# A change to a kernel

A Trainium2 kernel in raw Bass. Each change is traced through the code before it is run; then its result is given, and at the end why.

## The inputs

From the reference program:

~~~python
kernel_name = 'mk_seq_postln_d1_jaxref_r8_513749'
_drawn_inputs = setup_inputs
def setup_inputs(seed: int=0):
    np.random.seed(seed)
    _w = jnp.asarray
    def _L0_attn_setup():
        import jax, jax.numpy as jnp
        import numpy as np
        import math
        FEATURE_DIM = 128
        NUM_HEADS = 16
        HEAD_SIZE = FEATURE_DIM // NUM_HEADS
        key = jax.random.key(seed)
        ks = jax.random.split(key, 5)
        B, T, C = (4, 256, FEATURE_DIM)
        scale = 1.0 / math.sqrt(C)
        x = jax.random.normal(ks[0], (B, T, C), dtype=jnp.float32)
        W_qkv = jax.random.uniform(ks[1], (3 * C, C), jnp.float32, -scale, scale)
        b_qkv = jax.random.uniform(ks[2], (3 * C,), jnp.float32, -scale, scale)
        W_out = jax.random.uniform(ks[3], (C, C), jnp.float32, -scale, scale)
        b_out = jax.random.uniform(ks[4], (C,), jnp.float32, -scale, scale)
        return {'x': x, 'W_qkv': W_qkv, 'b_qkv': b_qkv, 'W_out': W_out, 'b_out': b_out}
    _L0_attn_in = _L0_attn_setup()
    def _L0_ffn_setup():
        import jax, jax.numpy as jnp
        import numpy as np
        NUM_EXPERTS = 8
        TOP_K = 2
        ROUTE_SCALE = 1.0
        DIM = 128
        HID = 128
        B, S = (2, 512)
        key = jax.random.key(seed)
        ks = jax.random.split(key, 9)
        sc = 0.05
        return {'x': jax.random.normal(ks[0], (B, S, DIM), dtype=jnp.float32), 'gate_w': jax.random.normal(ks[1], (NUM_EXPERTS, DIM), dtype=jnp.float32) * sc, 'w1': jax.random.normal(ks[2], (NUM_EXPERTS, HID, DIM), dtype=jnp.float32) * sc, 'w2': jax.random.normal(ks[3], (NUM_EXPERTS, DIM, HID), dtype=jnp.float32) * sc, 'w3': jax.random.normal(ks[4], (NUM_EXPERTS, HID, DIM), dtype=jnp.float32) * sc, 'sw1': jax.random.normal(ks[5], (HID, DIM), dtype=jnp.float32) * sc, 'sw2': jax.random.normal(ks[6], (DIM, HID), dtype=jnp.float32) * sc, 'sw3': jax.random.normal(ks[7], (HID, DIM), dtype=jnp.float32) * sc, 'expert_bias': jnp.zeros((NUM_EXPERTS,), dtype=jnp.float32)}
    _L0_ffn_in = _L0_ffn_setup()
    _d = {'L0_attn_x': _L0_attn_in['x'], 'L0_attn_W_qkv': _L0_attn_in['W_qkv'], 'L0_attn_b_qkv': _L0_attn_in['b_qkv'], 'L0_attn_W_out': _L0_attn_in['W_out'], 'L0_attn_b_out': _L0_attn_in['b_out'], 'L0_ffn_gate_w': _L0_ffn_in['gate_w'], 'L0_ffn_w1': _L0_ffn_in['w1'], 'L0_ffn_w2': _L0_ffn_in['w2'], 'L0_ffn_w3': _L0_ffn_in['w3'], 'L0_ffn_sw1': _L0_ffn_in['sw1'], 'L0_ffn_sw2': _L0_ffn_in['sw2'], 'L0_ffn_sw3': _L0_ffn_in['sw3'], 'L0_ffn_expert_bias': _L0_ffn_in['expert_bias']}
    _x0 = _d['L0_attn_x']
    _d['L0_attn_x'] = jax.random.normal(jax.random.fold_in(jax.random.key(seed), 1), (32, 256, 128), dtype=_x0.dtype)
    del _x0
    return _d
def setup_inputs(seed=0):
    import zlib
    import numpy as np
    out = dict(_drawn_inputs(seed))
    spreads = {'L0_ffn_expert_bias': (0.0, 0.31)}
    factors = {'L0_ffn_gate_w': 2.791}
    for name, (base, spread) in spreads.items():
        noise = np.random.default_rng([zlib.crc32(name.encode()), seed]).standard_normal(out[name].shape)
        drawn = base * np.exp(spread * noise) if base else spread * noise
        out[name] = jnp.asarray(drawn.astype(out[name].dtype))
    for name, factor in factors.items():
        out[name] = (out[name] * factor).astype(out[name].dtype)
    return out
~~~

## The kernel

This version passes the check below. Parts that the changes do not touch are left out, as marked.

~~~python
from contextlib import ExitStack
import numpy as np
import concourse.bass as bass
from concourse import mybir
ALU = mybir.AluOpType
ACT = mybir.ActivationFunctionType
AX_X = mybir.AxisListType.X
F32 = mybir.dt.float32
BF16 = mybir.dt.bfloat16
F32R = mybir.dt.float32r
P = 128
RING = 4
PARTS = 3
QPART = (0, 0, 0, 1, 1, 2)
KPART = (0, 1, 2, 0, 1, 0)
TWO_ONES = float(np.array([0x3F803F80], np.uint32).view(np.float32)[0])
HALF = 64
class Batch:
    def __init__(self, i, c, batches):
        self.i, self.c = i, c
        self.n = i * RING + c
        self.ring = c % RING
        self.looped = not isinstance(i, int)
        self.live = self.looped or 0 <= c < batches
    def later(self, k):
        assert not self.looped or self.c >= k
        return self.c >= k
    def count(self, per, more):
        assert per * self.c + more >= 0
        return self.i * (RING * per) + (per * self.c + more)
    def lap(self, per, more):
        return self.i * per + (per * (self.c // RING) + more)
def attention_moe_layer(nc, x, xT, wqT, wkT, wvT, bq, bk, bv, woT, bo, gateT, ebias, rank, w1T, w3T, w2T, out):
    C, N = xT.shape
    B = 32
    T = N // B
    NT = T // P
    D = 8
    H = C // D
    E = gateT.shape[1]
    NE = E + 1
    TILES = N // P
    SCALE = float(D) ** -0.5
    EPS = 1e-5
    G = 512
    GT = G // P
    GROUPS = N // G
    NC = len(QPART)
    ROWS = NC * D
    PAIRS = H // 2
    assert C == P and H == 16 and NT == 2 and ROWS + 2 <= HALF
    with ExitStack() as ctx:
        def sb(name, shape, dt=F32):
            return ctx.enter_context(nc.sbuf_tensor(name, shape, dt))
        def sem(name):
            return ctx.enter_context(nc.semaphore(name))
        q_parts_dram = nc.dram_tensor("q_parts_dram", [RING, H, D, NC, T], BF16, kind="Internal").ap()
        k_parts_dram = nc.dram_tensor("k_parts_dram", [RING, H, D, NC, T], BF16, kind="Internal").ap()
        x1_dram = nc.dram_tensor("x1_dram", [TILES, P, C], F32, kind="Internal").ap()
        route_dram = nc.dram_tensor("route_dram", [TILES, E, P], F32, kind="Internal").ap()
        wq_sb, wk_sb, wv_sb, wo_sb = (sb(n, [P, C]) for n in ("wq_sb", "wk_sb", "wv_sb", "wo_sb"))
        bq_sb, bk_sb, bqs = sb("bq_sb", [P, 1]), sb("bk_sb", [P, 1]), sb("bqs", [P, 1])
        bv_sb = sb("bv_sb", [P, 1])
        bo_sb = sb("bo_sb", [P, C])
        gate_sb = sb("gate_sb", [P, E])
        ebias_sb, rank_sb = sb("ebias_sb", [P, E]), sb("rank_sb", [P, E])
        w_hi, w_lo = ([sb(f"{part}_{n}", [P, NE, P], F32R) for n in ("w1", "w3", "w2")] for part in ("hi", "lo"))
        ident, ident_bf = sb("ident", [P, P]), sb("ident_bf", [P, P], BF16)
        minus_half, ones = sb("minus_half", [P, GT]), sb("ones", [P, NT, 2, PAIRS])
        x1T = sb("x1T", [P, N])
        logits = sb("logits", [P, TILES, E])
        xT_sb = [sb(f"xT_sb{r}", [P, T]) for r in range(RING)]
        x_sb = [sb(f"x_sb{r}", [P, NT, C]) for r in range(2)]
        q_stack = [sb(f"q_stack{r}", [P, PAIRS, T], BF16) for r in range(RING)]
        k_stack = [sb(f"k_stack{r}", [P, PAIRS, T], BF16) for r in range(RING)]
        v_aug = [sb(f"v_aug{r}", [P, 2 * NT, 2, 4, 32]) for r in range(RING)]
        negmax = [sb(f"negmax{r}", [P, NT, H]) for r in range(2)]
        qf, kf, rq, rk = (sb(n, [P, T]) for n in ("qf", "kf", "rq", "rk"))
# ... lines 79 to 85 stand in the diff
        attc = sb("attc", [P, T])
        x_bo = sb("x_bo", [P, NT, C])
        res = sb("res", [P, NT, C])
        stats, mv = sb("stats", [P, NT, 6]), sb("mv", [P, NT, 2])
# ... lines 90 to 104 stand in the diff
        max_in = [sem(f"max_in{r}") for r in range(RING)]
        v_set = sem("v_set")
        max_mm, max_red = sem("max_mm"), sem("max_red")
        max_hi_set, max_lo_set, max_T, max_rows_set = sem("max_hi_set"), sem("max_lo_set"), sem("max_T"), sem("max_rows_set")
        score_mm, exp_done = sem("score_mm"), sem("exp_done")
        av_mm, att_sb = sem("av_mm"), sem("att_sb")
        tok_T, recip_set, att_norm = sem("tok_T"), sem("recip_set"), sem("att_norm")
        back_T, attc_set = sem("back_T"), sem("attc_set")
        y_mm, xbo_set, res_set = sem("y_mm"), sem("xbo_set"), sem("res_set")
# ... lines 114 to 128 stand in the diff
        DVE_SCORES, DVE_FIRST, DVE_SECOND, DVE_WEIGHTS = (-2, 4), (-2, 10), (-1, 4), (-1, 10)
        ACT_ROUTE = 4
        assert EARLY // NT <= B - 7
        FIRST, LOOPS = 3, (B - 8) // RING
        def slots(engine, body):
            for s in range(-4, FIRST):
                body(Slot(0, s))
# ... lines 136 to 153 stand in the diff
        w2_whole = v_aug[0][:].rearrange("p j u g c -> p (j u g c)").rearrange("p (n c) -> p n c", c=P)
        x_hi, x_lo = ([sb(f"x_{part}{r}", [P, G], F32R) for r in range(2)] for part in ("hi", "lo"))
        hs_hi, hs_lo = ([sb(f"hs_{part}{r}", [P, G], F32R) for r in range(DEPTH)] for part in ("hi", "lo"))
        w_stage = [x1T[:, m * NE * P:(m + 1) * NE * P].rearrange("p (n c) -> p n c", n=NE) for m in range(3)]
        best = sb("best", [P, TILES])
        stats2, mv2 = sb("stats2", [P, GT, 6]), sb("mv2", [P, GT, 2])
        var_eps2, rstd2 = sb("var_eps2", [P, GT]), sb("rstd2", [P, GT])
        up1_ps, up3_ps, down_ps = banks[0:3], banks[3:6], banks[6:8]
        exp_logits, route_step, weights_T, weightsT_set = (sem(n) for n in ("exp_logits", "route_step", "weights_T", "weightsT_set"))
        route_out = [sem(f"route_out{n}") for n in range(2)]
        weight_in, x1_in = [sem(f"weight_in{e}") for e in range(E)], [sem(f"x1_in{r}") for r in range(2)]
        w2_in, w_hi_set, w_lo_set, x_hi_set, x_lo_set = (sem(n) for n in ("w2_in", "w_hi_set", "w_lo_set", "x_hi_set", "x_lo_set"))
        gated_set, up_mm, act_set, hid_set, square_set, hids_set, down_mm = (
            sem(n) for n in ("gated_set", "up_mm", "act_set", "hid_set", "square_set", "hids_set", "down_mm"))
        hs_hi_set, hs_lo_dve, hs_lo_pool = sem("hs_hi_set"), sem("hs_lo_dve"), sem("hs_lo_pool")
        outT_set, out_T, res2_set, stats2_set, mv2_set, eps2_set, rstd2_set, y_set, y_out = (
            sem(n) for n in ("outT_set", "out_T", "res2_set", "stats2_set", "mv2_set", "eps2_set", "rstd2_set",
# ... lines 171 to 210 left out
        def _(sp):
            sp.dma_start(wq_sb[:], wqT).then_inc(w_in, 16)
            def load(b):
# ... lines 214 to 225 left out
            def slot(t):
# ... lines 227 to 266 left out
                if b.live:
                    sp.wait_ge(split_step, b.count(6, 6))
                    for part in range(PARTS):
                        first, count = QPART.index(part), QPART.count(part)
# ... lines 271 to 301 left out
        def _(pool):
# ... lines 303 to 309 left out
            pool.tensor_copy(ident_bf[:], ident[:]).then_inc(consts_set, 1)
            def split_x(g, r):
                pool.wait_ge(x_hi_set, g + 1)
                pool.tensor_tensor(x_lo[r][:], x1T[:, bass.ds(g * G, G)], x_hi[r][:], ALU.subtract).then_inc(x_lo_set, 1)
            def slot(t):
# ... lines 315 to 317 left out
                if b.live:
                    negated = negmax[b.ring % 2][:].rearrange("p i (u g) -> p i u g", u=2)
                    two = max_two[b.ring % 2]
                    pool.wait_ge(max_red, b.count(H, H))
# ... lines 322 to 326 left out
                b = t.norm
                if b.live:
# ... lines 329 to 331 left out
                    if b.later(1):
                        pool.wait_ge(x1_T, b.count(1, 0))
                        pool.wait_ge(x1_kept, b.count(16, 0))
                b = t.tail
                if b.live:
                    if b.c == 0 and not b.looped:
                        pool.wait_ge(c_in, 16 * 8)
                    pool.wait_ge(x_in[b.ring], b.lap(16, 16))
                    if b.later(1):
                        pool.wait_ge(res_set, b.count(1, 0))
                    pool.tensor_tensor(x_bo[:], x_sb[b.ring % 2][:], bo_sb[:].unsqueeze(1).to_broadcast([P, NT, C]), ALU.add).then_inc(xbo_set, 1)
                b = t.norm
                if b.live:
# ... lines 345 to 352 stand in the diff
                    for full, rest, parts in ((qf, rq, q_parts[b.ring % 2]), (kf, rk, k_parts[b.ring % 2])):
                        pool.tensor_tensor(rest[:], full[:], parts[:, 0, :], ALU.subtract).then_inc(split_step, 1)
                        pool.tensor_tensor(parts[:, 1, :], full[:], parts[:, 0, :], ALU.subtract).then_inc(split_step, 1)
                    pool.wait_ge(split_step, b.count(6, 2))
                    pool.tensor_tensor(q_parts[b.ring % 2][:, 2, :], rq[:], q_parts[b.ring % 2][:, 1, :], ALU.subtract).then_inc(split_step, 1)
                    pool.wait_ge(split_step, b.count(6, 4))
                    pool.tensor_tensor(k_parts[b.ring % 2][:, 2, :], rk[:], k_parts[b.ring % 2][:, 1, :], ALU.subtract).then_inc(split_step, 1)
                    if b.c == RING and not b.looped:
# ... lines 361 to 366 stand in the diff
                n, g = (n, g) if n >= 0 else (n + NE, g - 1)
                pool.tensor_tensor(hs_lo[n % DEPTH][:], (hid_s if n else hid)[n % DEPTH], hs_hi[n % DEPTH][:], ALU.subtract).then_inc(hs_lo_pool, 1)
            def group(g, r):
                for n in range(NE):
                    if n:
# ... lines 372 to 374 left out
                        pool.wait_ge(square_set, g * E + n)
                        pool.tensor_tensor(hid_s[n % DEPTH], hid[n % DEPTH], weight2_b[n - 1],
# ... lines 377 to 392 left out
        def _(act_e):
            def split_x(g, r):
                if not isinstance(g, int) or g:
                    act_e.wait_ge(up_mm, (g - 1) * (2 * NE))
                nc.scalar.activation(x_hi[r][:], x1T[:, bass.ds(g * G, G)], ACT.Copy).then_inc(x_hi_set, 1)
            def load_constants():
                for dst, src in ((wo_sb, woT), (bo_sb, bo.to_broadcast([P, C])),
                                 (gate_sb, gateT), (ebias_sb, ebias.to_broadcast([P, E])), (rank_sb, rank.to_broadcast([P, E])),
                                 (w_stage[0], w1T), (w_stage[1], w3T), (w_stage[2], w2T)):
                    act_e.dma_start(dst[:], src).then_inc(c_in, 16)
                for head in range(H):
                    half, u, hh = head // 8, head // 4 % 2, head % 4
                    row = half * 64 + hh * 2 * D + u * D
                    act_e.dma_start(bv_sb[row:row + D, :], bv[0, 0:1, head * D:head * D + D].rearrange("o d -> d o")).then_inc(bv_in, 16)
            def slot(t):
                if not t.soft.looped and t.soft.c == B:
                    act_e.wait_ge(x1T_kept, G // T)
                    split_x(0, 0)
                if not t.soft.looped and t.soft.c == B + 1:
                    act_e.wait_ge(av_mm, 4 * B)
                    act_e.dma_start(w2_whole, w2T[:, 0:w2_whole.shape[1]]).then_inc(w2_in, 16)
                for h in range(H):
# ... lines 415 to 423 stand in the diff
                    b = t.tail
                    if b.live and h == ACT_ATT:
                        act_e.wait_ge(av_mm, b.count(4, 4))
                        if b.later(1):
                            act_e.wait_ge(tok_T, b.count(1, 0))
                        nc.scalar.activation(attT[:], av_ps[:].rearrange("p (a t) -> p a t", a=2), ACT.Copy).then_inc(att_sb, 1)
                    if b.live and h == ACT_ATTC:
                        act_e.wait_ge(back_T, b.count(1, 1))
                        if b.c == 0 and not b.looped:
# ... lines 433 to 446 stand in the diff
                        if b.later(RING):
                            act_e.wait_ge(av_mm, b.count(4, 4 * (1 - RING)))
                        elif not b.later(1):
                            act_e.wait_ge(v_clear, 2 * RING)
# ... lines 451 to 473 stand in the diff
                        act_e.wait_ge(c_in, 16 * 8)
                        for m in range(3):
                            nc.scalar.activation(w_hi[m][:], w_stage[m], ACT.Copy).then_inc(w_hi_set, 1)
            slots(act_e, slot)
            act_e.wait_ge(logits_set, B)
            nc.scalar.activation(scores[:, EARLY:TILES, :], logits[:, EARLY:TILES, :], ACT.Exp, scale=-1.0).then_inc(exp_logits, 1)
            def drain(g, r):
# ... lines 481 to 483 left out
                nc.scalar.activation(outT[:], down_ps[r][:], ACT.Copy).then_inc(outT_set, 1)
            def square(g, e):
                act_e.wait_ge(weight_in[e], g * 16 + 16)
                if past(g, 1):
                    act_e.wait_ge(hids_set, g * E + (e - E + 1))
                nc.scalar.activation(weight2_b[e], weight_b[e], ACT.Square).then_inc(square_set, 1)
            def high_part(g, n):
# ... lines 491 to 496 left out
                nc.scalar.activation(hs_hi[n % DEPTH][:], (hid_s if n % NE else hid)[n % DEPTH], ACT.Copy).then_inc(hs_hi_set, 1)
            act_e.wait_ge(x1T_kept, B)
            def group(g, r):
                for n in range(NE):
                    if n:
                        act_e.wait_ge(gated_set, g * E + n)
# ... lines 503 to 506 left out
                    nc.scalar.activation(act[n % DEPTH], gated[n % DEPTH] if n else up1_ps[0][:], ACT.Silu).then_inc(act_set, 1)
                    if n < E:
# ... lines 509 to 517 left out
            for n in range(HI_LAG):
                if (n - HI_LAG) % NE in SPLIT:
                    high_part(GROUPS, n - HI_LAG)
# ... lines 521 to 553 stand in the diff
                    pe.wait_ge(exp_done, b.count(H, 4 * quad + 4))
                if quad == 0 and j == 0:
                    pe.wait_ge(v_set, b.count(2, 2))
                    if b.later(1):
# ... lines 558 to 564 stand in the diff
                pe.matmul(ps[:], w_hi[m][:, n, :], hi[:], start=start, stop=False)
                pe.matmul(ps[:], w_lo[m][:, n, :], hi[:], start=False, stop=False)
                return pe.matmul(ps[:], w_hi[m][:, n, :], lo[:], start=False, stop=stop)
# ... lines 568 to 574 left out
            def routing_by_tile(ps, first, last, n):
                pe.wait_ge(route_step, n * ROUTE_STEPS)
                for c in range(first, last):
                    mm = pe.transpose(ps[:, c * P:(c + 1) * P], weights[:, CHUNK * c:CHUNK * (c + 1), :].rearrange("p a e -> p (a e)"), ident[:])
                mm.then_inc(weights_T, 1)
            def slot(t):
                if not t.soft.looped and t.soft.c == B:
                    pe.wait_ge(max_red, H * B)
                    routing_by_tile(max_ps[2], 0, CHUNKS - 1, 1)
                if not t.soft.looped and t.soft.c == B + 1:
                    pe.wait_ge(w_lo_set, 3)
                    pe.wait_ge(exp_done, H * B)
                    pe.wait_ge(att_sb, B)
# ... lines 588 to 687 stand in the diff
                    pe.wait_ge(res2_set, g - 1)
                if n % NE in WHOLE:
                    if n % NE:
# ... lines 691 to 699 left out
            def by_tokens(g, r):
                pe.wait_ge(outT_set, g)
                for i in range(GT):
                    mm = pe.transpose(down_ps[r][:, i * P:(i + 1) * P], outT[:, i * P:(i + 1) * P], ident[:])
                mm.then_inc(out_T, 1)
# ... lines 705 to 721 left out
        def _(dve):
# ... lines 723 to 760 left out
            def routing_to_sbuf(ps, first, last, n):
                dve.wait_ge(weights_T, n)
                nc.vector.tensor_copy(weightsT[:, first:last, :], ps[:, first * P:last * P].rearrange("p (c t) -> p c t", t=P)).then_inc(weightsT_set, 1)
            def slot(t):
                if not t.soft.looped and t.soft.c == B:
                    routing_to_sbuf(max_ps[2], 0, CHUNKS - 1, 1)
                for h in range(H):
                    if not t.soft.looped and (t.soft.c - B, h) == DVE_SCORES:
                        dve.wait_ge(c_in, 16 * 8)
                        dve.wait_ge(exp_logits, 1)
                        dve.wait_ge(score_mm, H * (B - 2))
                        biased_scores(0, EARLY)
                    if not t.soft.looped and (t.soft.c - B, h) == DVE_FIRST:
                        first_choice(0, EARLY)
                    if not t.soft.looped and (t.soft.c - B, h) == DVE_SECOND:
                        second_choice(0, EARLY)
                    if not t.soft.looped and (t.soft.c - B, h) == DVE_WEIGHTS:
                        weights_of_both(0, EARLY)
                    if t.norm.live and h == DVE_AGGR:
                        dve.wait_ge(stats_set, t.norm.count(NT, NT))
                    b = t.maxi
                    if b.live:
                        dve.wait_ge(max_mm, b.count(H, h + 1))
# ... lines 784 to 792 stand in the diff
                        dve.wait_ge(mv_set, b.count(NT, NT))
# ... lines 794 to 803 stand in the diff
                        if b.later(1):
                            prev = Batch(b.i, b.c - 1, B)
                            dve.wait_ge(max_in[prev.ring], prev.lap(32, 32))
                        nc.vector.tensor_copy(max_rows[:], max_rows_ps).then_inc(max_rows_set, 1)
# ... lines 808 to 829 stand in the diff
                e = n - 1
                dve.wait_ge(up_mm, g * (2 * NE) + (2 * n + 1))
                if past(g, 1) or n > DEPTH:
                    dve.wait_ge(act_set, done(g, n - DEPTH))
                dve.wait_ge(weight_in[e], g * 16 + 16)
                nc.vector.tensor_tensor(gated[n % DEPTH], up1_ps[n % DEPTH][:], weight_b[e], ALU.mult).then_inc(gated_set, 1)
            def hidden(g, n):
# ... lines 837 to 840 left out
                elif n > DEPTH or past(g, 1):
# ... lines 842 to 848 left out
            def stats_of(g, r):
# ... lines 850 to 856 left out
                nc.vector.tensor_tensor(res2[:], down_ps[r][:].rearrange("p (i c) -> p i c", i=GT), x1_sb[r][:], ALU.add).then_inc(res2_set, 1)
                dve.wait_ge(res2_set, g)
                for i in range(GT):
                    nc.vector.bn_stats(stats2[:, i, :], res2[:, i, :]).then_inc(stats2_set, 1)
            def aggregate(g):
# ... lines 862 to 866 left out
                nc.vector.tensor_scalar(var_eps2[:], mv2[:, :, 1], EPS, None, ALU.add).then_inc(eps2_set, 1)
            def norm(g):
# ... lines 869 to 912 left out
def kernel(**inputs):
# ... lines 914 to 917 left out
    C = x.shape[-1]
    D, P_ = 8, 128
    H = C // D
    E = a["L0_ffn_gate_w"].shape[0]
# ... lines 922 to 953 left out
~~~

## The check

Each version is built for the chip and then run in the instruction-level simulator with its race detector on. The run must end, and the outputs must be finite and agree with the reference within bounds. A version can fail by a data race, a semaphore race, a deadlock, NaN or inf, wrong values, a read of memory that it has not written, or a refusal by the build. The simulator fills memory that was never written with NaN and refuses most reads of bytes that still belong to an earlier tile.

## Change 1, to the kernel above

~~~diff
--- before.py
+++ after.py
@@ -79,7 +79,7 @@
         q_parts, k_parts = ([sb(f"{n}{r}", [P, PARTS, T], BF16) for r in range(2)] for n in ("q_parts", "k_parts"))
         max_two = [sb(f"max_two{r}", [P, NT, 2, 2, PAIRS], BF16) for r in range(2)]
         max_rows = sb("max_rows", [2 * H, T], BF16)
-        probs = [sb(f"probs{r}", [P, NT, T]) for r in range(8)]
+        probs = [sb(f"probs{r}", [P, NT, T]) for r in range(H)]
         attT = sb("attT", [P, 2, T])
         recip_sum = sb("recip_sum", [P, 8 * NT, 2])
         att_tok = sb("att_tok", [P, 8 * NT, 2, D])
@@ -90,15 +90,15 @@
         var_eps, rstd = sb("var_eps", [P, NT]), sb("rstd", [P, NT])
         x1_new, x1T_new = sb("x1_new", [P, NT, C]), sb("x1T_new", [P, T])
         banks = [ctx.enter_context(nc.psum_tensor(f"bank{n}", [P, 512], F32)) for n in range(8)]
-        max_ps, score_ps, av_ps = banks[0:3], banks[3:5], banks[5]
-        misc_act, misc_dve = banks[6], banks[7]
-        max_rows_ps = misc_dve[0:2 * H, T:2 * T].bitcast(BF16)[:, 0:T]
+        max_ps, score_ps, av_ps, misc = banks[0:3], banks[3:6], banks[6], banks[7]
+        max_rows_ps = misc[0:2 * H, 0:T].bitcast(BF16)[:, 0:T]
+        gate_ps = misc[:, T:T + NT * E].rearrange("p (i e) -> p i e", i=NT)
         wv_in, bv_in = sem("wv_in"), sem("bv_in")
         w_in, xT_in, x_in = sem("w_in"), [sem(f"xT_in{r}") for r in range(RING)], [sem(f"x_in{r}") for r in range(RING)]
         c_in = sem("c_in")
         k_ones, v_clear, consts_set = sem("k_ones"), sem("v_clear"), sem("consts_set")
         bqs_set = sem("bqs_set")
-        qk_mm, v_mm = sem("qk_mm"), sem("v_mm")
+        q_mm, k_mm, v_mm = sem("q_mm"), sem("k_mm"), sem("v_mm")
         qk_f = sem("qk_f")
         split_step, parts_out = sem("split_step"), sem("parts_out")
         stack_in = [sem(f"stack_in{r}") for r in range(RING)]
@@ -114,15 +114,15 @@
         stats_set, mv_set, eps_set, rstd_set = sem("stats_set"), sem("mv_set"), sem("eps_set"), sem("rstd_set")
         x1_set, x1_kept, x1_T, x1T_set, x1T_kept = (sem(n) for n in ("x1_set", "x1_kept", "x1_T", "x1T_set", "x1T_kept"))
         gate_mm, logits_set = sem("gate_mm"), sem("logits_set")
-        MAX_BANK = [h % 3 for h in range(H - 1)] + [1]
-        MAX_BACK = [next(d for d in range(1, H) if MAX_BANK[(h - d) % H] == MAX_BANK[h]) for h in range(H)]
+        BANK = [h % 3 for h in range(H - 1)] + [1]
+        BACK = [next(d for d in range(1, H) if BANK[(h - d) % H] == BANK[h]) for h in range(H)]
         class Slot:
             def __init__(self, i, s):
-                self.load, self.proj, self.stack, self.maxi, self.neg, self.soft, self.tail, self.norm = (
-                    Batch(i, s + k, B) for k in (5, 4, 3, 2, 1, 0, -1, -2))
-        PE_MAX, PE_V, PE_X1T, PE_TOK, PE_QK, PE_GATE, PE_BACK, PE_Y = 1, 5, 6, 8, 7, 11, 12, 15
-        DVE_AGGR, DVE_MAX, DVE_TOK, DVE_GATE, DVE_RES = 1, 2, 9, 12, 15
-        ACT_ATT, ACT_X1T, ACT_V, ACT_Q, ACT_K, ACT_ATTC = 2, 6, 6, 8, 9, 13
+                self.load, self.proj, self.stack, self.maxi, self.neg, self.soft, self.tail, self.norm, self.gated = (
+                    Batch(i, s + k, B) for k in (5, 4, 3, 2, 1, 0, -1, -2, -3))
+        PE_Y, PE_MAX, PE_V, PE_Q, PE_K, PE_TOK, PE_X1T, PE_BACK = range(PAIRS)
+        DVE_RES, DVE_AGGR, DVE_MAX, DVE_TOK = 1, 2, 3, 11
+        ACT_ATT, ACT_V, ACT_Q, ACT_K, ACT_X1T, ACT_ATTC = 4, 5, 7, 9, 13, 15
         CHUNK = P // E
         CHUNKS = TILES // CHUNK
         EARLY = (CHUNKS - 1) * CHUNK
@@ -136,18 +136,18 @@
             with engine.Fori(0, LOOPS) as i:
                 for s in range(FIRST, FIRST + RING):
                     body(Slot(i, s))
-            for s in range(FIRST + RING * LOOPS, B + 2):
+            for s in range(FIRST + RING * LOOPS, B + 3):
                 body(Slot(0, s))
         DEPTH = 3
         LAG, HID_LAG, LO_LAG, HI_LAG, POOL_LAG = 4, 1, 3, 1, 1
         places = [stack[:].rearrange("p h t -> p (h t)").bitcast(F32)[:, n * G:(n + 1) * G]
                   for stack in q_stack + k_stack for n in range(PAIRS * T // 2 // G)]
-        places += [sb(f"place{n}", [P, G])[:] for n in range(16)]
+        places += [sb(f"place{n}", [P, G])[:] for n in range(8)]
         def take(count):
             return [places.pop(0) for _ in range(count)]
         scores, biased, equal, weights, first_sel = (v.rearrange("p (a e) -> p a e", e=E) for v in take(5))
         gated, act, hid, hid_s = (take(DEPTH) for _ in range(4))
-        weight_b, weight2_b = [v[:].rearrange("p j t -> p (j t)") for v in probs], take(E)
+        weight_b, weight2_b = ([v[:].rearrange("p j t -> p (j t)") for v in probs[n:n + E]] for n in (0, E))
         weightsT, outT, y_sb, res2 = take(4)
         weightsT, y_sb, res2 = (v.rearrange("p (a c) -> p a c", c=P) for v in (weightsT, y_sb, res2))
         x1_sb = [v.rearrange("p (a c) -> p a c", c=P) for v in take(2)]
@@ -345,8 +345,6 @@
                     for i in range(NT):
                         pool.tensor_scalar(x1_new[:, i, :], res[:, i, :], mv[:, i, 0:1], rstd[:, i:i + 1],
                                            ALU.subtract, ALU.mult).then_inc(x1_set, 1)
-                    pool.wait_ge(x1T_set, b.count(1, 1))
-                    pool.tensor_copy(x1T[:, bass.ds(b.n * T, T)], x1T_new[:]).then_inc(x1T_kept, 1)
                 b = t.proj
                 if b.live:
                     pool.wait_ge(qk_f, b.count(4, 4))
@@ -361,6 +359,10 @@
                         for m in range(3):
                             pool.wait_ge(w_hi_set, m + 1)
                             pool.tensor_tensor(w_lo[m][:], w_stage[m], w_hi[m][:], ALU.subtract).then_inc(w_lo_set, 1)
+                b = t.norm
+                if b.live:
+                    pool.wait_ge(x1T_set, b.count(1, 1))
+                    pool.tensor_copy(x1T[:, bass.ds(b.n * T, T)], x1T_new[:]).then_inc(x1T_kept, 1)
             slots(pool, slot)
             def low_part(g, n):
                 pool.wait_ge(hs_hi_set, split_done(g, n))
@@ -415,9 +417,9 @@
                     b = t.soft
                     if b.live:
                         act_e.wait_ge(score_mm, b.count(H, h + 1))
-                        if h % 4 == 0 and b.later(1) or h >= 8 and h % 4 == 0:
-                            act_e.wait_ge(av_mm, b.count(4, h // 4 - 1))
-                        nc.scalar.activation(probs[h % 8][:], score_ps[h % 2][:].rearrange("p (j t) -> p j t", j=NT), ACT.Exp).then_inc(exp_done, 1)
+                        if h % 4 == 0 and b.later(1):
+                            act_e.wait_ge(av_mm, b.count(4, h // 4 - 3))
+                        nc.scalar.activation(probs[h][:], score_ps[BANK[h]][:].rearrange("p (j t) -> p j t", j=NT), ACT.Exp).then_inc(exp_done, 1)
                     if not b.looped and b.c == B - 3 and h == ACT_ROUTE:
                         act_e.wait_ge(logits_set, EARLY // NT)
                         nc.scalar.activation(scores[:, 0:EARLY, :], logits[:, 0:EARLY, :], ACT.Exp, scale=-1.0).then_inc(exp_logits, 1)
@@ -433,14 +435,14 @@
                             act_e.wait_ge(bv_in, 16 * H)
                         if b.later(1):
                             act_e.wait_ge(y_mm, b.count(1, 0))
-                        nc.scalar.activation(attc[:], misc_act[:, 0:T], ACT.Identity, bias=bv_sb[:, 0:1]).then_inc(attc_set, 1)
+                        nc.scalar.activation(attc[:], misc[:, 0:T], ACT.Identity, bias=bv_sb[:, 0:1]).then_inc(attc_set, 1)
                     b = t.norm
                     if b.live and h == ACT_X1T:
                         act_e.wait_ge(x1_T, b.count(1, 1))
                         if b.later(1):
                             act_e.wait_ge(gate_mm, b.count(1, 0))
                             act_e.wait_ge(x1T_kept, b.count(1, 0))
-                        nc.scalar.activation(x1T_new[:], misc_act[:, 0:T], ACT.Copy).then_inc(x1T_set, 1)
+                        nc.scalar.activation(x1T_new[:], misc[:, 0:T], ACT.Copy).then_inc(x1T_set, 1)
                     b = t.stack
                     if b.live and h == ACT_V:
                         act_e.wait_ge(v_mm, b.count(1, 1))
@@ -451,23 +453,24 @@
                         for u in range(2):
                             nc.scalar.activation(
                                 v_aug[b.ring][:, :, u, :, D * u:D * u + D],
-                                misc_dve[:, 0:T].rearrange("p (a u g d) -> p a u g d", u=2, g=4, d=D)[:, :, u], ACT.Copy).then_inc(v_set, 1)
+                                misc[:, 0:T].rearrange("p (a u g d) -> p a u g d", u=2, g=4, d=D)[:, :, u], ACT.Copy).then_inc(v_set, 1)
                     b = t.proj
                     if b.live and h == ACT_Q:
                         if b.c == 0 and not b.looped:
                             act_e.wait_ge(w_in, 16 * 4)
                             nc.scalar.activation(bqs[:], bq_sb[:], ACT.Copy, scale=SCALE).then_inc(bqs_set, 1)
                             act_e.wait_ge(bqs_set, 1)
-                        act_e.wait_ge(qk_mm, b.count(1, 1))
+                        act_e.wait_ge(q_mm, b.count(1, 1))
                         if b.later(1):
                             act_e.wait_ge(split_step, b.count(6, 0))
                         if b.later(2):
                             act_e.wait_ge(parts_out, b.count(96, -96))
-                        nc.scalar.activation(qf[:], misc_act[:, 0:T], ACT.Identity, bias=bqs[:, 0:1], scale=SCALE).then_inc(qk_f, 1)
-                        nc.scalar.activation(q_parts[b.ring % 2][:, 0, :], misc_act[:, 0:T], ACT.Identity, bias=bqs[:, 0:1], scale=SCALE).then_inc(qk_f, 1)
+                        nc.scalar.activation(qf[:], misc[:, 0:T], ACT.Identity, bias=bqs[:, 0:1], scale=SCALE).then_inc(qk_f, 1)
+                        nc.scalar.activation(q_parts[b.ring % 2][:, 0, :], misc[:, 0:T], ACT.Identity, bias=bqs[:, 0:1], scale=SCALE).then_inc(qk_f, 1)
                     if b.live and h == ACT_K:
-                        nc.scalar.activation(kf[:], misc_act[:, T:2 * T], ACT.Identity, bias=bk_sb[:, 0:1]).then_inc(qk_f, 1)
-                        nc.scalar.activation(k_parts[b.ring % 2][:, 0, :], misc_act[:, T:2 * T], ACT.Identity, bias=bk_sb[:, 0:1]).then_inc(qk_f, 1)
+                        act_e.wait_ge(k_mm, b.count(1, 1))
+                        nc.scalar.activation(kf[:], misc[:, 0:T], ACT.Identity, bias=bk_sb[:, 0:1]).then_inc(qk_f, 1)
+                        nc.scalar.activation(k_parts[b.ring % 2][:, 0, :], misc[:, 0:T], ACT.Identity, bias=bk_sb[:, 0:1]).then_inc(qk_f, 1)
                         if b.c == 0 and not b.looped:
                             load_constants()
                     if b.live and h == 12 and b.c == RING and not b.looped:
@@ -521,33 +524,29 @@
             drain(GROUPS, 1)
         @block.tensor
         def _(pe):
-            def both_scores(shifted, ahead, h):
+            def shifted_scores(b, h, j):
+                if j == 0 and h == 0:
+                    pe.wait_ge(max_in[b.ring], b.lap(32, 32))
+                    if b.c == 0 and not b.looped:
+                        pe.wait_ge(c_in, 16 * 8)
+                if j == 0 and (b.later(1) or h >= BACK[h]):
+                    pe.wait_ge(exp_done, b.count(H, h + 1 - BACK[h]))
+                first, last = HALF * (h % 2), HALF * (h % 2) + ROWS + 2
+                mm = pe.matmul(score_ps[BANK[h]][:, j * T:(j + 1) * T], k_stack[b.ring][first:last, h // 2, j * P:(j + 1) * P],
+                               q_stack[b.ring][first:last, h // 2, :], start=True, stop=True)
+                if j == NT - 1:
+                    mm.then_inc(score_mm, 1)
+            def row_maxima_scores(b, h, i):
+                if i == 0 and h == 0:
+                    pe.wait_ge(stack_in[b.ring], b.lap(64, 64))
+                if i == 0 and (b.later(1) or h >= BACK[h]):
+                    pe.wait_ge(max_red, b.count(H, h + 1 - BACK[h]))
                 other = 1 - h % 2
-                if shifted.live:
-                    if h == 0:
-                        pe.wait_ge(max_in[shifted.ring], shifted.lap(32, 32))
-                        if shifted.c == 0 and not shifted.looped:
-                            pe.wait_ge(c_in, 16 * 8)
-                    if shifted.later(1) or h >= 2:
-                        pe.wait_ge(exp_done, shifted.count(H, h - 1))
-                if ahead.live:
-                    if h == 0:
-                        pe.wait_ge(stack_in[ahead.ring], ahead.lap(64, 64))
-                    if ahead.later(1) or h >= MAX_BACK[h]:
-                        pe.wait_ge(max_red, ahead.count(H, h + 1 - MAX_BACK[h]))
-                for n in range(NT):
-                    if shifted.live:
-                        first, last = HALF * (h % 2), HALF * (h % 2) + ROWS + 2
-                        mm = pe.matmul(score_ps[h % 2][:, n * T:(n + 1) * T], k_stack[shifted.ring][first:last, h // 2, n * P:(n + 1) * P],
-                                       q_stack[shifted.ring][first:last, h // 2, :], start=True, stop=True)
-                        if n == NT - 1:
-                            mm.then_inc(score_mm, 1)
-                    if ahead.live:
-                        first, last = HALF * other, HALF * other + ROWS
-                        mm = pe.matmul(max_ps[MAX_BANK[h]][:, n * T:(n + 1) * T], q_stack[ahead.ring][first:last, h // 2, n * P:(n + 1) * P],
-                                       k_stack[ahead.ring][first:last, h // 2, :], start=True, stop=True)
-                        if n == NT - 1:
-                            mm.then_inc(max_mm, 1)
+                first, last = HALF * other, HALF * other + ROWS
+                mm = pe.matmul(max_ps[BANK[h]][:, i * T:(i + 1) * T], q_stack[b.ring][first:last, h // 2, i * P:(i + 1) * P],
+                               k_stack[b.ring][first:last, h // 2, :], start=True, stop=True)
+                if i == NT - 1:
+                    mm.then_inc(max_mm, 1)
             def values(b, quad, j):
                 half, u = quad // 2, quad % 2
                 if j == 0:
@@ -558,7 +557,7 @@
                         pe.wait_ge(att_sb, b.count(1, 0))
                 for hh in range(4):
                     mm = pe.matmul(av_ps[32 * hh:32 * hh + 32, half * T:(half + 1) * T], v_aug[b.ring][:, 2 * j + half, u, hh, :],
-                                   probs[4 * (quad % 2) + hh][:, j, :], start=(u == 0 and j == 0), stop=(u == 1 and j == 1))
+                                   probs[4 * quad + hh][:, j, :], start=(u == 0 and j == 0), stop=(u == 1 and j == 1))
                 if j == 1:
                     mm.then_inc(av_mm, 1)
             def product(ps, m, n, hi, lo, start=True, stop=True):
@@ -588,100 +587,106 @@
                     pe.wait_ge(weightsT_set, 1)
                     for n in range(EARLY_UPS):
                         up(0, n, 0)
-                for h in range(H):
-                    if t.maxi.live or t.soft.live:
-                        both_scores(t.soft, t.maxi, h)
+                for p in range(PAIRS):
+                    for h in (2 * p, 2 * p + 1):
+                        for n in range(NT):
+                            if t.soft.live:
+                                shifted_scores(t.soft, h, n)
+                            if t.maxi.live:
+                                row_maxima_scores(t.maxi, h, n)
+                    if t.soft.live and p >= 3:
+                        values(t.soft, (p - 3) // 2, (p - 3) % 2)
+                    if t.tail.live and p == 0:
+                        values(t.tail, 2, 1)
+                    if t.tail.live and p == 1:
+                        values(t.tail, 3, 0)
+                        values(t.tail, 3, 1)
+                    b = t.gated
+                    if b.live and p == PE_Y:
+                        pe.wait_ge(x1T_set, b.count(1, 1))
+                        if t.norm.live:
+                            pe.wait_ge(attc_set, t.norm.count(1, 1))
+                        for i in range(NT):
+                            mm = pe.matmul(gate_ps[:, i, :], x1T_new[:, i * P:(i + 1) * P], gate_sb[:], start=True, stop=True)
+                        mm.then_inc(gate_mm, 1)
+                    b = t.norm
+                    if b.live and p == PE_Y:
+                        pe.wait_ge(attc_set, b.count(1, 1))
+                        for i in range(NT):
+                            mm = pe.matmul(misc[:, i * P:(i + 1) * P], attc[:, i * P:(i + 1) * P], wo_sb[:], start=True, stop=True)
+                        mm.then_inc(y_mm, 1)
                     b = t.neg
-                    if b.live and h == PE_MAX:
+                    if b.live and p == PE_MAX:
                         pe.wait_ge(max_lo_set, b.count(1, 1))
-                        if t.tail.live and t.tail.later(1):
-                            pe.wait_ge(res_set, t.tail.count(1, 0))
+                        if t.norm.live:
+                            pe.wait_ge(res_set, t.norm.count(1, 1))
+                        elif t.stack.live:
+                            pe.wait_ge(qk_f, t.stack.count(4, 4))
                         if b.c == 0 and not b.looped:
                             pe.wait_ge(consts_set, 5)
                         for i in range(NT):
                             mm = pe.transpose(max_rows_ps[:, i * P:(i + 1) * P],
                                               max_two[b.ring % 2][:, i].rearrange("p u m g -> p (u m g)"), ident_bf[:])
                         mm.then_inc(max_T, 1)
-                    if t.tail.live and h in (1, 2):
-                        values(t.tail, 3, h - 1)
-                    if t.soft.live and h >= 5 and (h - 5) % 4 < 2:
-                        values(t.soft, (h - 5) // 4, (h - 5) % 4)
                     b = t.stack
-                    if b.live and h == PE_V:
+                    if b.live and p == PE_V:
                         if b.c == 0 and not b.looped:
                             pe.wait_ge(wv_in, 16)
                         pe.wait_ge(xT_in[b.ring], b.lap(16, 16))
                         if t.neg.live:
                             pe.wait_ge(max_rows_set, t.neg.count(1, 1))
-                        elif b.later(1):
-                            pe.wait_ge(v_set, b.count(2, 0))
+                        else:
+                            pe.wait_ge(qk_f, b.count(4, 4))
                         for i in range(NT):
-                            mm = pe.matmul(misc_dve[:, i * P:(i + 1) * P], xT_sb[b.ring][:, i * P:(i + 1) * P], wv_sb[:], start=True, stop=True)
+                            mm = pe.matmul(misc[:, i * P:(i + 1) * P], xT_sb[b.ring][:, i * P:(i + 1) * P], wv_sb[:], start=True, stop=True)
                         mm.then_inc(v_mm, 1)
-                    b = t.norm
-                    if b.live and h == PE_X1T:
-                        pe.wait_ge(x1_set, b.count(2, 2))
-                        pe.wait_ge(attc_set, b.count(1, 1))
-                        for i in range(NT):
-                            mm = pe.transpose(misc_act[:, i * P:(i + 1) * P], x1_new[:, i, :], ident[:])
-                        mm.then_inc(x1_T, 1)
-                    b = t.tail
-                    if b.live and h == PE_TOK:
-                        pe.wait_ge(att_sb, b.count(1, 1))
-                        if t.neg.live:
-                            pe.wait_ge(max_rows_set, t.neg.count(1, 1))
+                    b = t.proj
+                    if b.live and p == PE_Q:
+                        if b.c == 0 and not b.looped:
+                            pe.wait_ge(w_in, 16 * 4)
+                        pe.wait_ge(xT_in[b.ring], b.lap(16, 16))
                         if t.stack.live:
                             pe.wait_ge(v_set, t.stack.count(2, 2))
-                        if t.norm.live:
+                        pe.matmul(misc[:, 0:T], wq_sb[:], xT_sb[b.ring][:], start=True, stop=True).then_inc(q_mm, 1)
+                    if b.live and p == PE_K:
+                        pe.wait_ge(qk_f, b.count(4, 2))
+                        pe.matmul(misc[:, 0:T], wk_sb[:], xT_sb[b.ring][:], start=True, stop=True).then_inc(k_mm, 1)
+                    b = t.tail
+                    if b.live and p == PE_TOK:
+                        pe.wait_ge(att_sb, b.count(1, 1))
+                        if t.proj.live:
+                            pe.wait_ge(qk_f, t.proj.count(4, 4))
+                        elif t.stack.live:
+                            pe.wait_ge(v_set, t.stack.count(2, 2))
+                        elif t.neg.live:
+                            pe.wait_ge(max_rows_set, t.neg.count(1, 1))
+                        elif t.norm.live:
                             pe.wait_ge(res_set, t.norm.count(1, 1))
                         for i in range(NT):
                             for half in range(2):
-                                mm = pe.transpose(misc_dve[:, (2 * i + half) * P:(2 * i + half + 1) * P],
+                                mm = pe.transpose(misc[:, (2 * i + half) * P:(2 * i + half + 1) * P],
                                                   attT[:, half, i * P:(i + 1) * P], ident[:])
                         mm.then_inc(tok_T, 1)
-                    b = t.proj
-                    if b.live and h == PE_QK:
-                        if b.c == 0 and not b.looped:
-                            pe.wait_ge(w_in, 16 * 4)
-                        pe.wait_ge(xT_in[b.ring], b.lap(16, 16))
-                        if b.later(1):
-                            pe.wait_ge(qk_f, b.count(4, 0))
-                        if t.tail.live and t.tail.later(1):
-                            pe.wait_ge(attc_set, t.tail.count(1, 0))
-                        if t.norm.live:
-                            pe.wait_ge(x1T_set, t.norm.count(1, 1))
-                        pe.matmul(misc_act[:, 0:T], wq_sb[:], xT_sb[b.ring][:], start=True, stop=True)
-                        pe.matmul(misc_act[:, T:2 * T], wk_sb[:], xT_sb[b.ring][:], start=True, stop=True).then_inc(qk_mm, 1)
                     b = t.norm
-                    if b.live and h == PE_GATE:
-                        pe.wait_ge(x1T_set, b.count(1, 1))
+                    if b.live and p == PE_X1T:
+                        pe.wait_ge(x1_set, b.count(2, 2))
                         if t.tail.live:
                             pe.wait_ge(att_norm, t.tail.count(1, 1))
-                        pe.wait_ge(res_set, b.count(1, 1))
                         for i in range(NT):
-                            mm = pe.matmul(misc_dve[:, i * E:(i + 1) * E], x1T_new[:, i * P:(i + 1) * P], gate_sb[:], start=True, stop=True)
-                        mm.then_inc(gate_mm, 1)
+                            mm = pe.transpose(misc[:, i * P:(i + 1) * P], x1_new[:, i, :], ident[:])
+                        mm.then_inc(x1_T, 1)
                     b = t.tail
-                    if b.live and h == PE_BACK:
+                    if b.live and p == PE_BACK:
                         pe.wait_ge(att_norm, b.count(1, 1))
-                        if t.proj.live:
-                            pe.wait_ge(qk_f, t.proj.count(4, 4))
                         if t.norm.live:
                             pe.wait_ge(x1T_set, t.norm.count(1, 1))
                         for i in range(NT):
-                            mm = pe.transpose(misc_act[:, i * P:(i + 1) * P],
+                            mm = pe.transpose(misc[:, i * P:(i + 1) * P],
                                               att_tok[:, 8 * i:8 * i + 8].rearrange("p a u d -> p (a u d)"), ident[:])
                         mm.then_inc(back_T, 1)
-                    if b.live and h == PE_Y:
-                        pe.wait_ge(attc_set, b.count(1, 1))
-                        pe.wait_ge(att_norm, b.count(1, 1))
-                        if t.norm.live:
-                            pe.wait_ge(logits_set, t.norm.count(1, 1))
-                        for i in range(NT):
-                            mm = pe.matmul(misc_dve[:, i * P:(i + 1) * P], attc[:, i * P:(i + 1) * P], wo_sb[:], start=True, stop=True)
-                        mm.then_inc(y_mm, 1)
             slots(pe, slot)
             pe.wait_ge(w2_in, 16)
+            pe.wait_ge(logits_set, B)
             pe.wait_ge(x1T_kept, B)
             def down(g, n, r):
                 if n == 0 and past(g, 2):
@@ -784,9 +789,24 @@
                         if h == 0 and b.later(2):
                             dve.wait_ge(max_lo_set, b.count(1, -1))
                         column = PAIRS * (1 - h % 2) + h // 2
-                        nc.vector.tensor_reduce(negmax[b.ring % 2][:, :, column], max_ps[MAX_BANK[h]][:].rearrange("p (i s) -> p i s", i=NT),
+                        nc.vector.tensor_reduce(negmax[b.ring % 2][:, :, column], max_ps[BANK[h]][:].rearrange("p (i s) -> p i s", i=NT),
                                                 AX_X, ALU.max, negate=True).then_inc(max_red, 1)
+                    b = t.gated
+                    if b.live and h == DVE_RES:
+                        dve.wait_ge(gate_mm, b.count(1, 1))
+                        if t.norm.live:
+                            dve.wait_ge(y_mm, t.norm.count(1, 1))
+                        nc.vector.tensor_copy(logits[:, bass.ds(b.n * NT, NT), :], gate_ps).then_inc(logits_set, 1)
                     b = t.norm
+                    if b.live and h == DVE_RES:
+                        dve.wait_ge(y_mm, b.count(1, 1))
+                        dve.wait_ge(xbo_set, b.count(1, 1))
+                        if b.later(1):
+                            dve.wait_ge(x1_set, b.count(2, 0))
+                        nc.vector.tensor_tensor(res[:], misc[:, 0:T].rearrange("p (i c) -> p i c", i=NT), x_bo[:], ALU.add).then_inc(res_set, 1)
+                        dve.wait_ge(res_set, b.count(1, 1))
+                        for i in range(NT):
+                            nc.vector.bn_stats(stats[:, i, :], res[:, i, :]).then_inc(stats_set, 1)
                     if b.live and h == DVE_AGGR:
                         for i in range(NT):
                             nc.vector.bn_aggr(mv[:, i, :], stats[:, i, :]).then_inc(mv_set, 1)
@@ -794,10 +814,6 @@
                         if b.later(1):
                             dve.wait_ge(rstd_set, b.count(1, 0))
                         nc.vector.tensor_scalar(var_eps[:], mv[:, :, 1], EPS, None, ALU.add).then_inc(eps_set, 1)
-                    if b.live and h == DVE_GATE:
-                        dve.wait_ge(gate_mm, b.count(1, 1))
-                        nc.vector.tensor_copy(logits[:, bass.ds(b.n * NT, NT), :],
-                                              misc_dve[:, 0:NT * E].rearrange("p (i e) -> p i e", i=NT)).then_inc(logits_set, 1)
                     b = t.neg
                     if b.live and h == DVE_MAX:
                         dve.wait_ge(max_T, b.count(1, 1))
@@ -808,22 +824,13 @@
                     b = t.tail
                     if b.live and h == DVE_TOK:
                         dve.wait_ge(tok_T, b.count(1, 1))
-                        v = misc_dve[:].rearrange("p (a w) -> p a w", w=32)
+                        v = misc[:].rearrange("p (a w) -> p a w", w=32)
                         nc.vector.reciprocal(recip_sum[:], v[:, :, 2 * D:2 * D + 2]).then_inc(recip_set, 1)
                         dve.wait_ge(recip_set, b.count(1, 1))
                         if b.later(1):
                             dve.wait_ge(back_T, b.count(1, 0))
                         nc.vector.tensor_tensor(att_tok[:], v[:, :, 0:2 * D].rearrange("p a (u d) -> p a u d", u=2),
                                                 recip_sum[:].unsqueeze(3).to_broadcast([P, 8 * NT, 2, D]), ALU.mult).then_inc(att_norm, 1)
-                    if b.live and h == DVE_RES:
-                        dve.wait_ge(y_mm, b.count(1, 1))
-                        dve.wait_ge(xbo_set, b.count(1, 1))
-                        if t.norm.live:
-                            dve.wait_ge(x1_set, t.norm.count(2, 2))
-                        nc.vector.tensor_tensor(res[:], misc_dve[:, 0:T].rearrange("p (i c) -> p i c", i=NT), x_bo[:], ALU.add).then_inc(res_set, 1)
-                        dve.wait_ge(res_set, b.count(1, 1))
-                        for i in range(NT):
-                            nc.vector.bn_stats(stats[:, i, :], res[:, i, :]).then_inc(stats_set, 1)
             slots(dve, slot)
             dve.wait_ge(x1T_kept, B)
             def weigh(g, n):
~~~

### Trace

1. Hunks in order.
 - `probs` grows from 8 to 16 tiles.
 - Banks become `score_ps` 3:6, `av_ps` 6, `misc` 7, with `gate_ps` in `misc` columns 256:272. `qk_mm` becomes `q_mm` and `k_mm`.
 - `Slot` gains `gated` (s-3), and the PE, DVE and ACT positions change, `DVE_TOK` from 9 to 11 among them.
 - One more slot runs, and `places` has 8 own tiles instead of 16. `weight_b` and `weight2_b` become `probs[0:8]` and `probs[8:16]`.
 - Pool: the `x1T_kept` copy moves behind the proj work.
 - ACT: exp uses three banks and 16 probs, and its reads move to `misc`.
 - PE: the slot runs by pairs with new waits, and `logits_set` B is waited for after the slots.
 - DVE: the gate copy and the residual move to h=1 of `gated` and `norm`.

2. Space and places. `probs` adds 8 x 2 KiB and `places` drops 8 x 2 KiB, so the sum is unchanged. The stacks give 8 x 2 = 16 places, plus 8 own, so 24. The takes are 5 + 12 + 4 + 2 = 23. This fits.

3. `probs` reuse. At h=0, 4, 8 and 12 ACT waits for `av_mm` at 4c-3 up to 4c, which are quads 0 to 3 of the previous batch. Quad 2 j=1 and quad 3 of `tail` are issued at p=0 and p=1. The `values` waits `exp_done` 4*quad+4 match `probs[4 * quad + hh]`. Every overwrite is ordered.

4. Does one slot deadlock? In a middle slot:
 - Gate and y at p=0 need `attc_set` of the last slot.
 - `PE_MAX` p=1 needs `res_set` (DVE h=1). V at p=2 needs `max_rows_set` (DVE h=3, heads 2 and 3 already issued).
 - Q at p=3 needs `v_set` (ACT h=5, heads 4 and 5 issued at p=2). K at p=4 needs `qk_f` 4c+2 (ACT h=7).
 - TOK at p=5 needs `qk_f` 4c+4 (ACT h=9). X1T at p=6 needs `att_norm` (DVE h=11, whose `max_mm` comes from p=5).
 - BACK at p=7 needs `x1T_set` (ACT h=13, head 13 issued at p=6). `ACT_ATTC` at h=15 needs `back_T`.

 `BACK[15]` is 2, so head 15 needs exp of head 13, which precedes X1T on ACT. No cycle appears.

5. Is bank 7 shared without order? Each writer waits for the reader before it: `res_set`, `max_rows_set`, `v_set`, `qk_f`, `att_norm`, `x1T_set`, `attc_set`. `gate_ps` is read by DVE after `dve.wait_ge(y_mm, t.norm.count(1, 1))`, and before the residual on the same FIFO queue, so `res_set` covers it.
 - First trips: in slot -3 V waits for `qk_f` of batch 0. In slot -1 `PE_MAX` takes the `t.stack.live` branch.
 - Last trips: TOK in slot 28 uses `v_set`, in 29 and 30 `max_rows_set`, and in 31 and 32 `res_set`.
 - Gate of batch 31 runs in slot 34 after `x1T_set` 32, and `pe.wait_ge(logits_set, B)` guards later use of the bank.

6. Do `start=True` matmuls in one bank harm each other? The Trainium skill says first_mm clears the bank's bits, not its data. Gate and y are each single-step groups, so nothing is lost.

7. Residual chain. `res` is overwritten after `x1_set` 2c, `x_bo` after `res_set` of the batch before, and `x1T_new` after `gate_mm` and `x1T_kept` of the batch before. All of these are produced earlier or at p=0. The Pool move delays `x1T_kept` only.

8. Tail tiles. `weight2_b` is squared after `act_e.wait_ge(x1T_kept, B)`, which follows the last `values`. The `up` tiles are banks 0:6, and the early `up` runs behind `exp_done` H*B and `weightsT_set`. Later down-projections use banks 6 and 7, behind `att_sb` B, `x1T_kept` B and `logits_set` B. Lines 227 to 301 (SP loads) are left out.

9. The routing tiles alias the stacks. `take(5)` gives `scores` = q_stack0 first half, `biased` = q_stack0 second half, `equal` and `weights` = q_stack1, and `first_sel` = q_stack2 first half. At slot 30, h=4, DVE waits for `score_mm` H*(B-2) = 480, which is batches 0 to 29. That frees q_stack0 and q_stack1 (batch 29, ring 1). q_stack2 belongs to batch 30, which is `soft` in slot 30 itself.

10. What frees `first_sel` when `first_choice(0, EARLY)` runs at `DVE_FIRST` = (-2, 10)? EARLY = 48 tiles x 8 x 4 bytes = 1536 bytes. A pair in the stack is 256 x 2 = 512 bytes, so the tile overlies pairs 0 to 2, heads 0 to 5 of batch 30. Both PE halves of those pairs are read by `shifted_scores`.

11. In slot 30 `maxi` is batch 32, not live, so DVE makes no `max_mm` waits. Before the change `DVE_TOK` was 9: DVE waited for `tok_T`, issued at `PE_TOK` = 8 behind the scores of heads 0 to 8. TensorE matmuls complete in program order, as the Trainium skill states, so that wait covered heads 0 to 5.

12. After the change `DVE_TOK` is 11, behind `first_choice` at 10. The waits DVE passes in slot 30 before h=10 include `gate_mm` and `y_mm` (p=0), `stats_set`, `mv_set`, `max_T` (p=1, behind heads 0 to 3), `max_in` of batch 30, and `score_mm` 480. Heads 4 and 5 are issued at p=2. No printed wait orders their reads of q_stack2 pair 2 before the DVE write of `first_sel` tiles 32 to 47.

13. Can another chain close it? `res_set`, `x1_set`, `xbo_set` and `exp_logits` (slot 29) carry nothing from p=2. The bodies of `first_choice` and `biased_scores` are in lines 723 to 760, left out. That `first_choice` writes `first_sel` follows from the names only, and a wait on `score_mm` inside cannot be excluded. The printed lines show none.

14. Weighing. Pipeline, banks, probs and end slots close. The open place is `first_sel` over q_stack2 in slot 30, where the removed cover was the earlier `tok_T` wait. It is an unordered DVE write against a PE read, so a data race is the forecast, with the left-out body of `first_choice` as the doubt.

Verdict before the run: it fails with a data race (chance of passing: 36 in 100).

### Result

The version failed with a data race.

~~~text
RaceCondition: Single-core race (core 0)
WRITE(q_stack2) without proper synchronization with prior op READ(q_stack2) which is PE instruction #3490, but this WRITE is only synchronized with PE instructions through #3488.
Prior Instruction I-5442 :  PE Matmult out=[dt.float32@bank4_set+256:[[512, 128], [1, 256]]] in=[dt.bfloat16@q_stack2_set+512:[[2048, 50], [1, 256]], dt.bfloat16@k_stack2_set+640:[[2048, 50], [1, 128]]] start_tensor_calc=True stop_tensor_calc=True tile_size=(64, 128) tile_position=(0, 0)  update:S[score_mm]++1
Current Instruction I-7426 : DVE TensorTensor wait:S[route_step]>=7 out=[dt.float32@q_stack2_set:[[1024, 128], [1, 384]]] in=[dt.float32@q_stack1_set:[[1024, 128], [1, 384]], dt.float32@best_set:[[64, 128], [1, 48], [0, 8]]] op=AluOpType.is_equal  update:S[route_step]++1
~~~

## Trying a fix

Step 12 found it: the message's `q_stack2_set+512` read at `tile_position=(0, 0)`, beside `k_stack2_set+640`, is head 4, j=1, of batch 30. DVE I-7426 writes 384 fp32 over pairs 0 to 2. The repair must count through head 5: `score_mm` 486.

~~~diff
--- before.py
+++ after.py
@@ -777,4 +777,5 @@
                         biased_scores(0, EARLY)
                     if not t.soft.looped and (t.soft.c - B, h) == DVE_FIRST:
+                        dve.wait_ge(score_mm, H * (B - 2) + 6)
                         first_choice(0, EARLY)
                     if not t.soft.looped and (t.soft.c - B, h) == DVE_SECOND:
~~~

Head 5's increment is the sixth of batch 30 and follows all earlier score matmuls, so both row halves of pairs 0 to 2 are read before `first_sel` is written. PE reaches head 5 at p=2, before `tok_T`, and needs only `exp_done` through head 2 there, so no cycle arises. Space and counts stay. The remaining risk is a second fault after slot 30, in the extra slot or in left-out tail lines such as the loads into `weight_b`. Chance of passing: 83 in 100.

The patched version passed the check.

The run confirms that the added `score_mm` wait removes the reported race and that the rest passes the check, the extra slot and the tail included; the patched version was not run on a chip. It cures the fault: the count ends exactly at the last reader of pair 2. It gives up only a possible overlap of `first_choice` with heads 4 and 5. Placing `DVE_FIRST` behind `DVE_TOK` in the same slot is another place to mend, which was not run.

## Why change 1 failed

An engine may overwrite a reused buffer only after a wait that covers its last reader on another engine. The rule follows from the independent instruction streams that the Trainium skill's architecture page describes; that page calls unsynchronised access to one memory a real hazard. Before the change, `tok_T`, waited for at h=9 and issued behind heads 0 to 8, gave that cover. Change 1 moved that wait to h=11, behind `first_choice` at h=10, and the printed waits that DVE passes before it in slot 30 reach no further than heads 0 to 3 of batch 30. On a chip, head 4 or 5 could read overwritten queries.

The trace in hindsight. The forecast was right. Steps 9 to 12 decided it: place order, the 480, pairs 0 to 2, and the `tok_T` wait moved past h=10. Recounted, they hold. Step 13 rested on left-out lines: that `first_choice` writes `first_sel` was taken from names, and a `score_mm` wait inside could not be excluded. The message shows the DVE write and no ordering to the blamed read, which closes that doubt for the blamed read. The patched version passed with one more wait, so no second fault that the check can see lay behind the first.

To carry over. When a schedule change moves a wait later on an engine, list the reused buffers that engine writes between the old and new positions, and check that another wait still covers each buffer's last reader, batch by batch of the ring.
